# A change to a kernel

A Trainium2 kernel in raw Bass. Each change is traced through the code before it is run; then its result is given, and at the end why.

## The reference

~~~python
import numpy as np
import jax
import jax.numpy as jnp
def _softmax(x, axis=-1):
    return jax.nn.softmax(x, axis=axis)
def _gelu(x):
    return jax.nn.gelu(x, approximate=True)
def _silu(x):
    return jax.nn.silu(x)
def _sigmoid(x):
    return jax.nn.sigmoid(x)
def _layernorm(x, axis=-1, eps=1e-05):
    m = jnp.mean(x, axis=axis, keepdims=True)
    v = jnp.var(x, axis=axis, keepdims=True)
    return (x - m) / jnp.sqrt(v + eps)
def _scatter_add(tgt, idx, src, axis=0):
    return tgt.at[idx].add(src)
def _segment_sum(src, seg, n):
    return jax.ops.segment_sum(src, seg, n)
kernel_name = 'mk_macaron_d1_jaxref_r4_f77b80'
def setup_inputs(seed: int=0):
    np.random.seed(seed)
    _w = jnp.asarray
    def _L0_attn_setup():
        import jax, jax.numpy as jnp
        import numpy as np
        B, S, D = (4, 512, 256)
        KD, VD = (256, 256)
        key = jax.random.key(seed)
        ks = jax.random.split(key, 9)
        sc_in = 1.0 / np.sqrt(D)
        sc_v = 1.0 / np.sqrt(VD)
        return {'x': jax.random.normal(ks[0], (B, S, D), dtype=jnp.float32), 'Wq': jax.random.normal(ks[1], (KD, D), dtype=jnp.float32) * sc_in, 'bq': jax.random.normal(ks[2], (KD,), dtype=jnp.float32) * 0.01, 'Wk': jax.random.normal(ks[3], (KD, D), dtype=jnp.float32) * sc_in, 'bk': jax.random.normal(ks[4], (KD,), dtype=jnp.float32) * 0.01, 'Wv': jax.random.normal(ks[5], (VD, D), dtype=jnp.float32) * sc_in, 'bv': jax.random.normal(ks[6], (VD,), dtype=jnp.float32) * 0.01, 'Wo': jax.random.normal(ks[7], (D, VD), dtype=jnp.float32) * sc_v, 'bo': jax.random.normal(ks[8], (D,), dtype=jnp.float32) * 0.01}
    _L0_attn_in = _L0_attn_setup()
    def _L0_ffn_setup():
        import jax, jax.numpy as jnp
        import numpy as np
        B, S, D = (4, 512, 256)
        P = 9
        DM = D // 4
        EPS = 1e-05
        def _mix(x, mix_kernel):
            xp = jnp.pad(x, ((0, 0), (1, 1), (0, 0)))
            return mix_kernel[0] * xp[:, :-2] + mix_kernel[1] * xp[:, 1:-1] + mix_kernel[2] * xp[:, 2:]
        def _layernorm(h, gamma, beta):
            mu = jnp.mean(h, axis=-1, keepdims=True)
            var = jnp.var(h, axis=-1, keepdims=True)
            return (h - mu) * jax.lax.rsqrt(var + EPS) * gamma + beta
        key = jax.random.key(seed)
        ks = jax.random.split(key, 12)
        sc_in = 1.0 / np.sqrt(D)
        sc_mid = 1.0 / np.sqrt(DM)
        return {'x': jax.random.normal(ks[0], (B, S, D), dtype=jnp.float32), 'mix_kernel': jax.random.normal(ks[1], (3, D), dtype=jnp.float32) * 0.5, 'W1': jax.random.normal(ks[2], (P, D, DM), dtype=jnp.float32) * sc_in, 'b1': jnp.zeros((P, DM), dtype=jnp.float32), 'W2': jax.random.normal(ks[3], (P, DM, D), dtype=jnp.float32) * sc_mid, 'b2': jnp.zeros((P, D), dtype=jnp.float32), 'Wo1': jax.random.normal(ks[4], (D, DM), dtype=jnp.float32) * sc_in, 'bo1': jnp.zeros((DM,), dtype=jnp.float32), 'Wo2': jax.random.normal(ks[5], (DM, P), dtype=jnp.float32) * sc_mid, 'bo2': jnp.zeros((P,), dtype=jnp.float32), 'gamma': jnp.ones((D,), dtype=jnp.float32), 'beta': jnp.zeros((D,), dtype=jnp.float32)}
    _L0_ffn_in = _L0_ffn_setup()
    _d = {'L0_attn_x': _L0_attn_in['x'], 'L0_attn_Wq': _L0_attn_in['Wq'], 'L0_attn_bq': _L0_attn_in['bq'], 'L0_attn_Wk': _L0_attn_in['Wk'], 'L0_attn_bk': _L0_attn_in['bk'], 'L0_attn_Wv': _L0_attn_in['Wv'], 'L0_attn_bv': _L0_attn_in['bv'], 'L0_attn_Wo': _L0_attn_in['Wo'], 'L0_attn_bo': _L0_attn_in['bo'], 'L0_ffn_mix_kernel': _L0_ffn_in['mix_kernel'], 'L0_ffn_W1': _L0_ffn_in['W1'], 'L0_ffn_b1': _L0_ffn_in['b1'], 'L0_ffn_W2': _L0_ffn_in['W2'], 'L0_ffn_b2': _L0_ffn_in['b2'], 'L0_ffn_Wo1': _L0_ffn_in['Wo1'], 'L0_ffn_bo1': _L0_ffn_in['bo1'], 'L0_ffn_Wo2': _L0_ffn_in['Wo2'], 'L0_ffn_bo2': _L0_ffn_in['bo2'], 'L0_ffn_gamma': _L0_ffn_in['gamma'], 'L0_ffn_beta': _L0_ffn_in['beta']}
    _x0 = _d['L0_attn_x']
    _d['L0_attn_x'] = jax.random.normal(jax.random.fold_in(jax.random.key(seed), 1), (2, 4096, 256), dtype=_x0.dtype)
    del _x0
    return _d
def reference(L0_attn_x, L0_attn_Wq, L0_attn_bq, L0_attn_Wk, L0_attn_bk, L0_attn_Wv, L0_attn_bv, L0_attn_Wo, L0_attn_bo, L0_ffn_mix_kernel, L0_ffn_W1, L0_ffn_b1, L0_ffn_W2, L0_ffn_b2, L0_ffn_Wo1, L0_ffn_bo1, L0_ffn_Wo2, L0_ffn_bo2, L0_ffn_gamma, L0_ffn_beta):
    def _L0_attn_ref(x, Wq, bq, Wk, bk, Wv, bv, Wo, bo):
        import jax, jax.numpy as jnp
        import numpy as np
        B, S, D = (4, 512, 256)
        KD, VD = (256, 256)
        q = jnp.einsum('bsd,kd->bsk', x, Wq) + bq
        k = jnp.einsum('bsd,kd->bsk', x, Wk) + bk
        v = jnp.einsum('bsd,vd->bsv', x, Wv) + bv
        scores = jnp.einsum('bqk,bsk->bqs', q, k) / jnp.sqrt(jnp.float32(KD))
        sign_mask = jnp.sign(scores)
        sign_mask = sign_mask + (sign_mask == 0).astype(jnp.float32)
        seq = scores.shape[-1]
        causal = jnp.tril(jnp.ones((seq, seq), dtype=bool))
        masked = jnp.where(causal, scores * sign_mask, -jnp.inf)
        weights = jax.nn.softmax(masked, axis=2)
        out = jnp.einsum('bqs,bsv->bqv', weights, v)
        return jnp.einsum('bqv,dv->bqd', out, Wo) + bo
    def _L0_ffn_ref(x, mix_kernel, W1, b1, W2, b2, Wo1, bo1, Wo2, bo2, gamma, beta):
        import jax, jax.numpy as jnp
        import numpy as np
        B, S, D = (4, 512, 256)
        P = 9
        DM = D // 4
        EPS = 1e-05
        def _mix(x, mix_kernel):
            xp = jnp.pad(x, ((0, 0), (1, 1), (0, 0)))
            return mix_kernel[0] * xp[:, :-2] + mix_kernel[1] * xp[:, 1:-1] + mix_kernel[2] * xp[:, 2:]
        def _layernorm(h, gamma, beta):
            mu = jnp.mean(h, axis=-1, keepdims=True)
            var = jnp.var(h, axis=-1, keepdims=True)
            return (h - mu) * jax.lax.rsqrt(var + EPS) * gamma + beta
        x_mixed = _mix(x, mix_kernel)
        h = jnp.einsum('bsd,pdm->bspm', x_mixed, W1) + b1
        stacked_paths = jnp.einsum('bspm,pmd->bspd', h, W2) + b2
        scores = jnp.tanh(x_mixed @ Wo1 + bo1) @ Wo2 + bo2
        idx = jnp.argmax(scores, axis=-1)
        weights = jax.nn.one_hot(idx, P, dtype=stacked_paths.dtype)
        collapsed = jnp.einsum('bspd,bsp->bsd', stacked_paths, weights)
        return _layernorm(x + collapsed, gamma, beta)
    x = L0_attn_x
    x = x + 0.5 * _L0_ffn_ref(_layernorm(x, axis=-1), L0_ffn_mix_kernel, L0_ffn_W1, L0_ffn_b1, L0_ffn_W2, L0_ffn_b2, L0_ffn_Wo1, L0_ffn_bo1, L0_ffn_Wo2, L0_ffn_bo2, L0_ffn_gamma, L0_ffn_beta)
    x = x + _L0_attn_ref(_layernorm(x, axis=-1), L0_attn_Wq, L0_attn_bq, L0_attn_Wk, L0_attn_bk, L0_attn_Wv, L0_attn_bv, L0_attn_Wo, L0_attn_bo)
    x = x + 0.5 * _L0_ffn_ref(_layernorm(x, axis=-1), L0_ffn_mix_kernel, L0_ffn_W1, L0_ffn_b1, L0_ffn_W2, L0_ffn_b2, L0_ffn_Wo1, L0_ffn_bo1, L0_ffn_Wo2, L0_ffn_bo2, L0_ffn_gamma, L0_ffn_beta)
    return x
_drawn_inputs = setup_inputs
def setup_inputs(seed=0):
    import zlib
    import numpy as np
    out = dict(_drawn_inputs(seed))
    spreads = {'L0_ffn_b1': (0.0, 0.1),
     'L0_ffn_b2': (0.0, 0.1),
     'L0_ffn_bo1': (0.0, 0.1),
     'L0_ffn_bo2': (0.0, 0.1),
     'L0_ffn_gamma': (1.0, 0.2),
     'L0_ffn_beta': (0.0, 0.1)}
    factors = {'L0_attn_bq': 47.499, 'L0_attn_bk': 30.766, 'L0_attn_bv': 2.688, 'L0_attn_bo': 3.399}
    for name, (base, spread) in spreads.items():
        noise = np.random.default_rng([zlib.crc32(name.encode()), seed]).standard_normal(out[name].shape)
        drawn = base * np.exp(spread * noise) if base else spread * noise
        out[name] = jnp.asarray(drawn.astype(out[name].dtype))
    for name, factor in factors.items():
        out[name] = (out[name] * factor).astype(out[name].dtype)
    return out
~~~

## The kernel

This version passes the check below. Parts that the changes do not touch are left out, as marked.

~~~python
import concourse.bass as bass
from concourse import mybir
from contextlib import ExitStack
F32 = mybir.dt.float32
F16 = mybir.dt.float16
ALU = mybir.AluOpType
ACT = mybir.ActivationFunctionType
AX = mybir.AxisListType
P = 128
B, S, D = 2, 4096, 256
NP, DM = 9, 64
DC = D // P
TT = 512
SUB = TT // P
NTT = B * S // TT
NT = S // TT
HC = (DM + NP * DM) // P
EPS = 1e-5
XS = 64.0
WS = 64.0
QS = 32.0
BETA = 1.0 / 16
# ... lines 23 to 29 stand in the diff
            gamma, beta, out):
    x1 = nc.dram_tensor("x1_scratch", (B, S, D), F32, kind="Internal").ap()
    x2 = nc.dram_tensor("x2_scratch", (B, S, D), F32, kind="Internal").ap()
    def tiles(a):
        return a.rearrange("b (t u p) d -> (b t) p u d", u=SUB, p=P)
    x_t, x1_t, x2_t, out_t = tiles(x), tiles(x1), tiles(x2), tiles(out)
    ctx = ExitStack()
    with ctx:
        def sb(name, shape, dt=F32):
            return ctx.enter_context(nc.sbuf_tensor(name, shape, dt))
        def sem(name):
            return ctx.enter_context(nc.semaphore(name))
# ... lines 42 to 54 left out
        X = f1.take(NT * SUB * D)
        NTC = S + 2
        nT = f1.take(DC * NTC)
        Ns = f1.take(SUB * D)
# ... lines 59 to 73 left out
        w1_s = f1.take(DC * HC * P)
        w2_s = f1.take(HC * D)
# ... lines 76 to 91 left out
        rows_in = [ring[:, (RING * SUB * TT) - (i + 1) * SUB * D:(RING * SUB * TT) - i * SUB * D] for i in range(EARLY)]
# ... lines 93 to 97 left out
        w1_hi = sb("w1_hi", [P, DC, HC * P], F16)
        w1_lo = sb("w1_lo", [P, DC, HC * P], F16)
        w2_hi = sb("w2_hi", [P, HC, D], F16)
        w2_lo = sb("w2_lo", [P, HC, D], F16)
        wqk_hi = sb("wqk_hi", [P, DC, D], F16)
        wqk_lo = sb("wqk_lo", [P, DC, D], F16)
        wvo = sb("wvo", [P, DC, D + 8])
# ... lines 105 to 107 left out
        kmix = sb("kmix", [P, DC, 3])
        gamma_b = sb("gamma_b", [P, D])
        beta_b = sb("beta_b", [P, D])
# ... lines 111 to 119 left out
        oh_t = sb("oh_t", [NP, TT], F16)
        r_max = sb("r_max", [P, SUB])
# ... lines 122 to 133 stand in the diff
        ps_oh = PS[:, 7, TT // 2:].bitcast(F16)
        ps_s, ps_u, ps_x = PS[:, 0:4, :], PS[:, 4:6, :], PS[:, 6:8, :]
        waited = sem("waited")
        phase_done, weights_in, w2_cleared = sem("phase_done"), sem("weights_in"), sem("w2_cleared")
        attention_weights_in = sem("attention_weights_in")
# ... lines 139 to 145 stand in the diff
        r_neg, r_shift, z_done = sem("r_neg"), sem("r_shift"), sem("z_done")
        a_stat, a_var, a_eps, a_rstd, a_neg, a_part, a_shift, a_done = (
            sem("a_" + s) for s in ("stat", "var", "eps", "rstd", "neg", "part", "shift", "done"))
        nT_psum, nT_done, edges_set = sem("nT_psum"), sem("nT_done"), sem("edges_set")
        xa_done, mix_part, mix_done = sem("xa_done"), sem("mix_part"), sem("mix_done")
        xhi_done, xlo_done = sem("xhi_done"), sem("xlo_done")
        h_psum, hb_done, tanh_done = sem("h_psum"), sem("hb_done"), sem("tanh_done")
        route_psum, route_step, oh_done = sem("route_psum"), sem("route_step"), sem("oh_done")
        ohT_psum, ohT_done, mask_psum = sem("ohT_psum"), sem("ohT_done"), sem("mask_psum")
        hm_done, hhi_done, hlo_done = sem("hm_done"), sem("hhi_done"), sem("hlo_done")
        o_psum, y_done, xb_done, x1_done, stored = (sem("o_psum"), sem("y_done"), sem("xb_done"), sem("x1_done"),
                                                    sem("stored"))
        a_hi, a_lo, aT_psum, aT_hi, aT_lo = sem("a_hi"), sem("a_lo"), sem("aT_psum"), sem("aT_hi"), sem("aT_lo")
        q_psum, q_hi_done, spare_free = sem("q_psum"), sem("q_hi_done"), [sem("spare_free0"), sem("spare_free1")]
        s_psum, abs_done, tri_done, max_done = sem("s_psum"), sem("abs_done"), sem("tri_done"), sem("max_done")
        maxT_psum, maxrow_psum = sem("maxT_psum"), sem("maxrow_psum")
        sub_done, exp_done, phi_done, plo_done = sem("sub_done"), sem("exp_done"), sem("phi_done"), sem("plo_done")
        pv_done, u_done, out_psum, rden_done = sem("pv_done"), sem("u_done"), sem("out_psum"), sem("rden_done")
        a_first, a_in = [sem(f"a_first{i}") for i in range(EARLY)], sem("a_in")
        xr_in, xr_bo, x2_done, x2_stored = sem("xr_in"), sem("xr_bo"), sem("x2_done"), sem("x2_stored")
        block = ctx.enter_context(nc.Block())
        LOADS, ATTENTION_LOADS = 15, 8
        POOL_CONSTS = NP + 9
# ... lines 169 to 177 stand in the diff
        def within(eng, value, largest):
            if isinstance(value, int):
                return value
            return eng.snap(nc.s_assert_within(value, 0, largest, skip_runtime_bounds_check_because="loop bounds"))
# ... lines 182 to 200 left out
        def is_int(j, value):
            return isinstance(j, int) and j == value
        def cols(a, at, n):
            return a[:, bass.ds(at, n)]
        def rows4(a):
            return a.rearrange("p (u d) -> p u d", u=SUB)
        def dram_tile(a, i):
            return a[bass.ds(i, 1)].rearrange("a p u d -> p (a u) d")
# ... lines 209 to 222 left out
        def over_turns(eng, turn):
            for t in range(-AHEAD, 1):
                turn(t)
            with eng.Fori(1, NTT - AHEAD) as t:
# ... lines 227 to 232 stand in the diff
        def _(sp):
            def load(dst, src, columns=False):
                sp.dma_start(dst, src, allow_slow_non_contiguous=columns).then_inc(weights_in, 16)
# ... lines 236 to 266 left out
            def ffn(ph, src, dst):
                g0 = ph * NTT
                def load_rows(t):
# ... lines 270 to 274 left out
                    if not is_int(n, 0):
                        wait_apart(sp, x_in, 16 * n)
                    sp.dma_start(rows4(at), dram_tile(src, t)).then_inc(x_in, 16)
                def store(t):
                    wait_apart(sp, x1_done, g0 + t + 2)
                    wait_apart(sp, stored, 16 * (g0 + t + NT))
# ... lines 281 to 287 stand in the diff
                store(0)
                load_rows(NT)
                with sp.Fori(1, NTT - NT) as t:
                    store(t)
                    load_rows(t + NT)
# ... lines 293 to 307 stand in the diff
                    sp.dma_start(rows4(xr), dram_tile(x1_t, s)).then_inc(xr_in, 16)
                def store(j):
# ... lines 310 to 318 stand in the diff
                store(0)
                load_residual(1)
                for t in range(EARLY + 1, NT):
                    sp.wait_ge(aT_lo, DC * (b * NT + t) + DC)
                    sp.wait_ge(a_lo, b * NT + t)
# ... lines 324 to 335 left out
                sp.wait_ge(x2_stored, 16 * NT * (b + 1) + 1)
            sp.sem_inc(x2_stored, 1)
            sp.sem_inc(stored, 16 * NT)
# ... lines 339 to 345 stand in the diff
        def _(pool):
            g = nc.gpsimd
# ... lines 348 to 372 left out
            def norm_scale(value, i, sems, scale=1.0):
                var_ready, eps_done, rstd_done, neg_done, shift_done = sems
                inverse_root(var_ready, eps_done, rstd_done, i, value, scale)
                g.tensor_scalar(neg[:, i, :], mv[:, i, :, 0], -1.0, None, ALU.mult).then_inc(neg_done, 1)
                wait_apart(pool, neg_done, value)
                pool.wait_ge(rstd_done, value)
                g.tensor_tensor(shift[:, i, :], neg[:, i, :], rstd[:, i, :], ALU.mult).then_inc(shift_done, 1)
            def ffn(ph):
# ... lines 381 to 387 stand in the diff
                        norm_scale(value, 0, (r_var, r_eps, r_rstd, r_neg, r_shift))
                    if is_tile(t - 1) and not is_int(t, NTT):
                        pool.wait_ge(z_done, value)
                        g.tensor_tensor(rows4(z), rows4(z), gamma_b[:, :].unsqueeze(1).to_broadcast([P, SUB, D]),
                                        ALU.mult).then_inc(r_mid, 1)
                        pool.wait_ge(r_mid, value)
                        pool.wait_ge(xb_done, value)
                        g.tensor_tensor(cols(N, at, SUB * D), z, xb, ALU.add).then_inc(x1_done, 1)
                    if is_tile(t):
                        pool.wait_ge(x1_done, g0 + t + 1)
                        g.tensor_tensor(rows4(xb), rows4(cols(X, slot(t) * SUB * D, SUB * D)),
# ... lines 399 to 407 stand in the diff
                    if t >= 2:
                        pool.wait_ge(a_done, b * NT + (t - 1 if t < EARLY else t))
                    value = b * NT + t + 1
                    norm_scale(value, i, (a_var, a_eps, a_rstd, a_neg, a_part), scale=XS)
                    wait_apart(pool, a_part, value)
                    g.tensor_scalar(shift[:, i, :], shift[:, i, :], XS * BETA, None, ALU.add).then_inc(a_shift, 1)
                def key_low(t):
                    pool.wait_ge(a_hi, b * NT + t + 1)
                    g.tensor_tensor(cols(KV_lo, t * SUB * D, SUB * D), rows_in[t], cols(KV_hi, t * SUB * D, SUB * D),
                                    ALU.subtract).then_inc(a_lo, 1)
                def residual(j):
                    s = b * NT + j
# ... lines 420 to 430 stand in the diff
                residual(1)
                for t in range(EARLY, NT):
                    key_scale(t, 2)
                    key_low(t)
                    residual(t - EARLY + 2)
                with pool.Fori(NT - EARLY + 2, NT) as j:
                    residual(j)
# ... lines 438 to 491 stand in the diff
            dve.sem_inc(aT_lo, DC)
            dve.sem_inc(plo_done, 2)
            dve.sem_inc(spare_free[0], 1)
            dve.sem_inc(spare_free[1], 1)
            def row_sums(src, at, i, stat_done):
                for u in range(SUB):
                    ins = v.bn_stats(st[:, i, u, :], cols(src, at + u * D, D))
                ins.then_inc(stat_done, 1)
            def row_moments(i, stat_done, var_done, value):
                wait_apart(dve, stat_done, value)
                for u in range(SUB):
                    ins = v.bn_aggr(mv[:, i, u, :], st[:, i, u, :])
                ins.then_inc(var_done, 1)
            def ffn(ph):
# ... lines 506 to 509 left out
                v.memset(hb[0:DM, 0:TT], XS).then_inc(edges_set, 1)
                dve.wait_ge(edges_set, ph + 1)
                def input_sums(t):
                    if isinstance(t, int) and t <= AHEAD:
# ... lines 514 to 524 stand in the diff
                                           scalar=kmix[:, c, 0:1], in1=cols(xa, c * TT, TT), op0=ALU.mult, op1=ALU.add)\
                        .then_inc(mix_part, 1)
                def mixed_behind(t, c):
                    dve.wait_ge(mix_part, DC * (g0 + t) + c + 1)
                    v.scalar_tensor_tensor(out=cols(xm, c * TT, TT), in0=cols(nT, c * NTC + slot(t) * TT + 2, TT),
                                           scalar=kmix[:, c, 2:3], in1=cols(xm, c * TT, TT), op0=ALU.mult, op1=ALU.add)\
                        .then_inc(mix_done, 1)
# ... lines 532 to 576 left out
                def masked_low(t, c):
                    dve.wait_ge(hhi_done, HC * (g0 + t) + c + 1)
                    v.tensor_tensor(cols(hlo, c * TT, TT), cols(hm, (c % 2) * TT, TT), cols(hhi, c * TT, TT),
                                    ALU.subtract).then_inc(hlo_done, 1)
                def turn(t):
# ... lines 582 to 588 stand in the diff
                        masked(t, 2)
                        masked_low(t, 1)
# ... lines 591 to 616 left out
                    if choice:
                        masked(t + 1, 0)
                        masked(t + 1, 1)
# ... lines 620 to 626 stand in the diff
                    .then_inc(r_mid, 1)
                dve.wait_ge(r_mid, g0 + NTT)
                v.tensor_tensor(cols(N, slot(NTT - 1) * SUB * D, SUB * D), z, xb, ALU.add).then_inc(x1_done, 1)
            def attention(b):
                def key_stats(t, i):
                    if isinstance(t, int) and t < EARLY:
                        dve.wait_ge(a_first[t], 16 * b + 16)
# ... lines 634 to 706 left out
                def step(j):
# ... lines 708 to 710 left out
                    def first(i):
# ... lines 712 to 731 left out
                    if more:
                        group((j + 1, 0, False), None, first)
                    over_pairs(dve, j, lambda m: group((j + 1, m + 1, False) if more else None, (j, m, False),
                                                       first_pair if is_int(m, 0) else lambda i: None))
# ... lines 736 to 744 stand in the diff
                    key_lows(t)
# ... lines 746 to 749 left out
                key_lows(EARLY - 1)
                over_steps(dve, step)
                for u in range(SUB):
                    output(b * NT + NT - 1, u)
# ... lines 754 to 760 stand in the diff
            a = nc.scalar
            act.sem_inc(nT_done, 1)
            act.sem_inc(hb_done, 2)
            act.sem_inc(abs_done, SUB)
            act.sem_inc(u_done, 1)
            def ffn(ph):
                g0 = ph * NTT
                def normalised(t):
                    if not is_int(t, 0):
                        act.wait_ge(n_kept, g0 + t)
# ... lines 771 to 781 stand in the diff
                    a.activation(cols(N, slot(t) * SUB * D, SUB * D), Ns, ACT.Copy).then_inc(n_kept, 1)
                def middle(t):
                    for c in range(DC):
                        if not is_int(t, 0):
                            act.wait_ge(mix_part, DC * (g0 + t))
                        act.wait_ge(nT_done, DC * (g0 + t) + c + 2)
                        a.activation(cols(xa, c * TT, TT), cols(nT, c * NTC + slot(t) * TT + 1, TT), ACT.Copy,
                                     scale=kmix[:, c, 1:2]).then_inc(xa_done, 1)
# ... lines 790 to 794 left out
                def hidden(t, c):
                    k = HC * (g0 + t) + c
                    act.wait_ge(h_psum, k + 1)
                    if c == 0:
                        a.activation(th[0:DM, :], ps_h[0:DM, 0, :], ACT.Tanh, bias=bo1c[:, :], scale=1.0 / (XS * WS))\
                            .then_inc(tanh_done, 1)
                    if not is_int(t, 0):
                        act.wait_ge(hm_done, k - HC + 3)
                    rows = slice(DM if c == 0 else 0, P)
                    a.activation(hb[rows, c * TT:(c + 1) * TT], ps_h[rows, c % 2, :], ACT.Identity,
                                 bias=b1c[rows, c:c + 1], scale=1.0 / WS).then_inc(hb_done, 1)
# ... lines 806 to 808 left out
                def masked_high(t, c):
                    act.wait_ge(hm_done, HC * (g0 + t) + c + 3)
                    a.activation(cols(hhi, c * TT, TT), cols(hm, (c % 2) * TT, TT), ACT.Copy).then_inc(hhi_done, 1)
                def normal(t):
                    act.wait_ge(x1_done, g0 + t + 1)
                    act.wait_ge(r_shift, g0 + t + 1)
                    for u in range(SUB):
                        ins = a.activation(cols(z, u * D, D), cols(y, u * D, D), ACT.Identity,
                                           bias=shift[:, 0, u:u + 1], scale=rstd[:, 0, u:u + 1])
# ... lines 818 to 830 stand in the diff
                    if mix:
                        middle(t + 2)
                    if second:
# ... lines 834 to 859 stand in the diff
                    rows = rows_in[t if isinstance(t, int) else NT - 1]
                    act.wait_ge(a_shift, b * NT + t + 1)
                    for u in range(SUB):
                        ins = a.activation(cols(rows, u * D, D), cols(rows, u * D, D), ACT.Identity,
                                           bias=shift[:, i, u:u + 1], scale=rstd[:, i, u:u + 1])
# ... lines 865 to 877 left out
                def q_high(j, c):
                    act.wait_ge(q_psum, DC * (b * NT + j) + c + 1)
                    a.activation(cols(q_hi, (j & 1) * (DC * TT) + c * TT, TT), ps_x[:, c, :], ACT.Copy,
                                 scale=QS / (XS * WS)).then_inc(q_hi_done, 1)
                def absolute(i, diagonal, before, ring_m):
                    lo = i * P if diagonal else 0
                    act.wait_ge(s_psum, before + i + 1)
                    a.activation(cols(ring, ring_m + i * TT + lo, TT - lo), ps_s[:, i, lo:], ACT.Abs,
                                 scale=1.0 / (QS * XS * D ** 0.5)).then_inc(abs_done, 1)
# ... lines 887 to 918 left out
                def step(j):
# ... lines 920 to 923 left out
                    def first(i):
# ... lines 925 to 948 left out
                    over_pairs(act, j, lambda m: group((j + 1, m + 1, False) if more else None,
                                                       (j + 1, m + 2, False) if more else None,
                                                       (j, m, False), first_pair if is_int(m, 0) else lambda i: None))
                    if has_o(j):
                        group((j + 1, j, False) if more else None, (j + 1, j + 1, True) if more else None,
# ... lines 954 to 966 stand in the diff
                group(None, (0, 0, True), None, lambda i: None)
                absolute(SUB - 1, True, blocks(act, b, 0, 0), ring_at(act, 0, 0))
                key_highs(EARLY - 1)
                group(None, (1, 0, False), None, lambda i: None)
                over_steps(act, step)
                weighted(NT - 1)
# ... lines 973 to 979 stand in the diff
            t_ = nc.tensor
# ... lines 981 to 989 left out
            def transpose_rows(dst, rows, c):
                for u in range(SUB):
                    ins = t_.transpose(dst[:, u * P:(u + 1) * P], cols(rows, u * D + c * P, P), ident[:, :])
                return ins
            def fold():
                pe.wait_ge(attention_weights_in, 16 * ATTENTION_LOADS)
                for c in range(DC):
                    for d in range(DC):
                        ins = t_.transpose(PS[:, 6, d * D + c * P:d * D + (c + 1) * P],
                                           wo_s[:, c * D + d * P:c * D + (d + 1) * P], ident[:, :])
                ins.then_inc(woT_psum, 1)
                pe.wait_ge(folded, 3 * DC)
                wq_f, wk_f, wv_f = (wqkv_s[:, i * DC * D:(i + 1) * DC * D] for i in range(3))
                for d in range(DC):
                    for c in range(DC):
                        ins = t_.matmul(PS[:, d, 0:D], wq_f[:, c * D + d * P:c * D + (d + 1) * P],
                                        wk_f[:, c * D:(c + 1) * D], start=c == 0, stop=c == DC - 1)
                ins.then_inc(wqk_psum, 1)
                pe.wait_ge(woT_done, 1)
                for d in range(DC):
                    for c in range(DC):
                        ins = t_.matmul(PS[:, 2 + d, 0:D], wv_f[:, c * D + d * P:c * D + (d + 1) * P],
                                        wo_t[:, c * D:(c + 1) * D], start=c == 0, stop=c == DC - 1)
                ins.then_inc(wvo_psum, 1)
            pe.sem_inc(pv_done, SUB)
            pe.wait_ge(pool_const, POOL_CONSTS)
            def ffn(ph):
                g0 = ph * NTT
# ... lines 1018 to 1025 stand in the diff
                    x_at = (t & 1) * (DC * TT)
                    split_product(ps_h[:, c % 2, :],
                                  [((w1_hi[:, d, c * P:(c + 1) * P], w1_lo[:, d, c * P:(c + 1) * P]),
                                    (cols(xhi, x_at + d * TT, TT), cols(xlo, x_at + d * TT, TT)))
                                   for d in range(DC)], True, True).then_inc(h_psum, 1)
# ... lines 1031 to 1035 left out
                def choice(t):
                    pe.wait_ge(oh_done, g0 + t + 1)
                    for u in range(SUB):
                        ins = t_.transpose(ps_oh[0:NP, u * P:(u + 1) * P], oh[:, u, :], ident16[:, :])
                    ins.then_inc(ohT_psum, 1)
# ... lines 1041 to 1047 left out
                def path(t, c):
                    if c == 0:
                        pe.wait_ge(y_done, 2 * (g0 + t) + 2)
                    pe.wait_ge(hlo_done, HC * (g0 + t) + c + 1)
                    for u in range(SUB):
                        at = c * TT + u * P
                        ins = split_product(ps_o[:, u // 2, (u % 2) * D:(u % 2 + 1) * D],
                                            [((cols(hhi, at, P), cols(hlo, at, P)), (w2_hi[:, c, :], w2_lo[:, c, :]))],
                                            c == 0 and u % 2 == 0, c == HC - 1, skip=True)
                    if c == HC - 1:
                        ins.then_inc(o_psum, 1)
# ... lines 1059 to 1064 stand in the diff
                        hidden(t + 1, 0)
                    if second:
# ... lines 1067 to 1072 left out
                    if first:
                        route(t + 1)
                        hidden(t + 1, 2)
# ... lines 1076 to 1094 stand in the diff
                    if second:
                        path(t, 4)
# ... lines 1097 to 1099 left out
            def attention(b):
# ... lines 1101 to 1156 left out
                def step(j):
# ... lines 1158 to 1204 left out
                    if is_int(j, 0):
                        keys_wait(EARLY - 1)
                        pe.wait_ge(a_lo, b * NT + EARLY)
                    elif isinstance(j, int) and j >= EARLY:
                        pe.wait_ge(a_lo, b * NT + j + 1)
                    wait_apart(pe, u_done, s + 1)
                    over_pairs(pe, j, lambda m: group((j + 1, m + 2, False) if has_next(j, 1) else None,
                                                      (j, m, False), first_pair if is_int(m, 0) else lambda i: None))
# ... lines 1213 to 1219 stand in the diff
                    for c in range(DC):
                        keys(t, c, key_bank(t))
# ... lines 1222 to 1224 left out
                keys_wait(EARLY - 2)
# ... lines 1226 to 1231 left out
                for u in range(SUB):
                    output(b * NT + NT - 1, b * SPARE + SPARE, u)
# ... lines 1234 to 1240 stand in the diff
        "L0_ffn_bo1", "L0_ffn_Wo2", "L0_ffn_bo2", "L0_ffn_gamma", "L0_ffn_beta"]
def kernel(**inputs):
# ... lines 1243 to 1255 left out
~~~

## The check

Each version is built for the chip and then run in the instruction-level simulator with its race detector on. The run must end, and the outputs must be finite and agree with the reference within bounds. A version can fail by a data race, a semaphore race, a deadlock, NaN or inf, wrong values, a read of memory that it has not written, or a refusal by the build. The simulator fills memory that was never written with NaN and refuses most reads of bytes that still belong to an earlier tile. The race detector takes semaphore waits and drains, with what follows from them, as order. Queue order serves between TensorE's matmuls and transposes, except in the row-tile case below; on another engine it does not order a compute instruction's write after an earlier compute instruction's read, whatever the distance. It also counts as data races, when nothing orders them, two engines on one PSUM bank and 32-partition quadrant, reads included; two matmuls from different row tiles of one tiling mode into one bank and quadrant; and two Pool instructions in which different Q7 cores both read or both write the same 16 partitions, the cores being counted from each operand's start partition. A wait on an engine's compute instruction covers its earlier compute instructions. Most reads of SBUF or PSUM bytes last written under another tensor's name are refused, padding included.

## Change 1, to the kernel above

~~~diff
--- before.py
+++ after.py
@@ -23,7 +23,7 @@
 P_LOG = 8.317766166719343
 MASKED = -1e30
 AHEAD = 5
-FIRST = 2
+SETS = 4
 EARLY = 5
 RING = 10
 def macaron(nc, x, Wq, bq, Wk, bk, Wv, bv, Wo, bo, mix, W1, b1, W2, b2, Wo1, bo1, Wo2, bo2,
@@ -122,12 +122,12 @@
         r_eq = sb("r_eq", [P, SUB, NP])
         r_pr = sb("r_pr", [P, SUB, NP])
         r_top = sb("r_top", [P, SUB])
-        st = sb("st", [P, 4, SUB, 6])
-        mv = sb("mv", [P, 4, SUB, 2])
-        rstd = sb("rstd", [P, 4, SUB])
-        veps = sb("veps", [P, 4, SUB])
-        neg = sb("neg", [P, 4, SUB])
-        shift = sb("shift", [P, 4, SUB])
+        st = sb("st", [P, SETS, SUB, 6])
+        mv = sb("mv", [P, SETS, SUB, 2])
+        rstd = sb("rstd", [P, SETS, SUB])
+        veps = sb("veps", [P, SETS, SUB])
+        neg = sb("neg", [P, SETS, SUB])
+        shift = sb("shift", [P, SETS, SUB])
         PS = ctx.enter_context(nc.psum_tensor("PS", [P, 8, TT], F32))
         ps_h, ps_m, ps_o, ps_n = PS[:, 0:2, :], PS[:, 2:4, :], PS[:, 4:6, :], PS[:, 6, :]
         ps_route = PS[:, 7, 0:SUB * 16].rearrange("p (u e) -> p u e", u=SUB)[:, :, 0:NP]
@@ -139,7 +139,7 @@
         pool_const, fold_step, folded, woT_psum = sem("pool_const"), sem("fold_step"), sem("folded"), sem("woT_psum")
         woT_done, wqk_psum, wvo_psum = sem("woT_done"), sem("wqk_psum"), sem("wvo_psum")
         x_first, x_in = [sem(f"x_first{i}") for i in range(AHEAD + 1)], sem("x_in")
-        weights_ready = sem("weights_ready")
+        kmix_ready, weights_ready = sem("kmix_ready"), sem("weights_ready")
         n_stat, n_var, n_eps, n_rstd, n_neg, n_shift, n_done, n_kept = (
             sem("n_" + s) for s in ("stat", "var", "eps", "rstd", "neg", "shift", "done", "kept"))
         r_stat, r_var, r_eps, r_rstd, r_mid = (sem("r_" + s) for s in ("stat", "var", "eps", "rstd", "mid"))
@@ -169,9 +169,9 @@
         def wait_apart(eng, semaphore, value):
             eng.wait_ge(semaphore, value)
             eng.sem_inc(waited, 1)
-        def barrier(eng, k):
+        def barrier(eng):
             eng.drain().then_inc(phase_done, 1)
-            wait_apart(eng, phase_done, 5 * k)
+            wait_apart(eng, phase_done, 5)
         def slot(t):
             return t & (NT - 1)
         BLOCKS = SUB * NT * (NT + 1) // 2
@@ -227,6 +227,13 @@
                 turn(t)
             for t in range(NTT - AHEAD, NTT + 1):
                 turn(t)
+        def early(t):
+            return isinstance(t, int) and t < AHEAD
+        def rows_set(t):
+            return 3 if early(t) and t % 2 == 1 else 1
+        def rows_bank(t, c):
+            return PS[:, 4, :] if early(t) and t < AHEAD - 1 and c == 1 else ps_n
+        FOLD_STEPS = 4 + 2 * DC
         def is_tile(t):
             return not isinstance(t, int) or 0 <= t < NTT
         @block.sync
@@ -281,7 +288,7 @@
                     sp.dma_start(dram_tile(dst, t), rows4(cols(N, slot(t) * SUB * D, SUB * D))).then_inc(stored, 16)
                 for t in range(NT):
                     load_rows(t)
-                    if t == 1 and ph == 0:
+                    if t == 2 and ph == 0:
                         load_weights()
                 if ph == 0:
                     load_attention_weights()
@@ -293,15 +300,16 @@
                 with sp.Fori(NTT - NT, NTT - 1) as t:
                     store(t)
                 if ph == 0:
+                    sp.wait_ge(mix_done, DC * NTT)
+                    sp.wait_ge(n_kept, NTT)
                     load_first_keys(0)
                 store(NTT - 1)
             def load_first_keys(b):
-                for t in range(FIRST):
+                for t in range(EARLY):
                     sp.dma_start(rows4(rows_in[t]), dram_tile(x1_t, b * NT + t)).then_inc(a_first[t], 16)
             def attention(b):
                 def load_keys(t):
-                    sp.dma_start(rows4(rows_in[t]), dram_tile(x1_t, b * NT + t))\
-                        .then_inc(a_first[t] if t < EARLY else a_in, 16)
+                    sp.dma_start(rows4(rows_in[t]), dram_tile(x1_t, b * NT + t)).then_inc(a_in, 16)
                 def load_residual(j):
                     s = b * NT + j
                     sp.wait_ge(x2_stored, 16 * s + 1)
@@ -310,9 +318,6 @@
                     s = b * NT + j
                     sp.wait_ge(x2_done, SUB * s + SUB)
                     sp.dma_start(dram_tile(x2_t, s), rows4(xr)).then_inc(x2_stored, 16)
-                barrier(sp, 1 + b)
-                for t in range(FIRST, EARLY):
-                    load_keys(t)
                 sp.wait_ge(stored, 16 * (NTT + NT))
                 load_keys(EARLY)
                 load_residual(0)
@@ -339,7 +344,7 @@
             ffn(0, x_t, x1_t)
             for b in range(B):
                 attention(b)
-            barrier(sp, 1 + B)
+            barrier(sp)
             ffn(1, x2_t, out_t)
             sp.wait_ge(stored, 16 * (2 * NTT + NT))
         @block.gpsimd
@@ -381,7 +386,7 @@
                 g0 = ph * NTT
                 def turn(t):
                     if ph == 0 and is_int(t, 0):
-                        wait_apart(pool, weights_ready, 1)
+                        wait_apart(pool, weights_ready, 2)
                     if is_tile(t - 1):
                         value = g0 + t
                         at = slot(t - 1) * SUB * D
@@ -399,9 +404,12 @@
                                         beta_b[:, :].unsqueeze(1).to_broadcast([P, SUB, D]), ALU.add)\
                             .then_inc(xb_done, 1)
                     if is_tile(t + AHEAD):
-                        if not is_int(t, -AHEAD):
+                        if early(t + AHEAD):
+                            if t + AHEAD >= 2:
+                                pool.wait_ge(n_done, g0 + t + AHEAD - 1)
+                        else:
                             pool.wait_ge(n_done, g0 + t + AHEAD)
-                        norm_scale(g0 + t + AHEAD + 1, 1, (n_var, n_eps, n_rstd, n_neg, n_shift))
+                        norm_scale(g0 + t + AHEAD + 1, rows_set(t + AHEAD), (n_var, n_eps, n_rstd, n_neg, n_shift))
                 over_turns(pool, turn)
             def attention(b):
                 def key_scale(t, i):
@@ -420,11 +428,10 @@
                     pool.wait_ge(xr_in, 16 * s + 16)
                     g.tensor_tensor(rows4(xr), rows4(xr), bo_b[:, :].unsqueeze(1).to_broadcast([P, SUB, D]),
                                     ALU.add).then_inc(xr_bo, 1)
-                for t in range(FIRST):
+                for t in range(EARLY):
                     key_scale(t, 2 + t % 2)
-                barrier(pool, 1 + b)
-                for t in range(FIRST, EARLY):
-                    key_scale(t, 2 + t % 2)
+                pool.wait_ge(x1_done, NTT + 1)
+                pool.wait_ge(pv_done, b * BLOCKS + SUB)
                 for t in range(EARLY):
                     key_low(t)
                 residual(0)
@@ -438,54 +445,59 @@
             ffn(0)
             with pool.Fori(0, B) as b:
                 attention(b)
-            barrier(pool, 1 + B)
+            barrier(pool)
             ffn(1)
         @block.vector
         def _(dve):
             v = nc.vector
             v.memset(w2_s[:, 0:D], 0.0).then_inc(w2_cleared, 1)
-            def prepare():
+            def prepare_first():
+                w1h, w1l = (w[:, :, :].rearrange("p a b -> p (a b)") for w in (w1_hi, w1_lo))
                 dve.wait_ge(weights_in, 16 * LOADS)
-                w1h, w1l, w2h, w2l = (w[:, :, :].rearrange("p a b -> p (a b)") for w in (w1_hi, w1_lo, w2_hi, w2_lo))
-                v.tensor_scalar(kmix[:, :, :], kmix[:, :, :], XS, None, ALU.mult)
-                v.tensor_scalar(w1h, w1_s, WS, None, ALU.mult)
-                v.tensor_scalar(w2h, w2_s, WS, None, ALU.mult).then_inc(fold_step, 1)
+                v.tensor_scalar(kmix[:, :, :], kmix[:, :, :], XS, None, ALU.mult).then_inc(kmix_ready, 1)
+                v.tensor_scalar(w1h, w1_s, WS, None, ALU.mult).then_inc(fold_step, 1)
                 v.tensor_scalar(b1c[:, 1:HC], b1_s[:, 1:HC], XS, None, ALU.mult)
                 v.tensor_scalar(b1c[DM:P, 0:1], b1_s[DM:P, 0:1], XS, None, ALU.mult)
-                v.tensor_scalar(gamma_b[:, :], gamma_b[:, :], 0.5, None, ALU.mult)
-                v.tensor_scalar(beta_b[:, :], beta_b[:, :], 0.5, None, ALU.mult)
                 dve.wait_ge(pool_const, POOL_CONSTS)
                 v.tensor_copy(ident16[:, :], ident[:, :])
                 dve.wait_ge(fold_step, 1)
-                v.scalar_tensor_tensor(out=w1l, in0=w1_s, scalar=WS, in1=w1h, op0=ALU.mult, op1=ALU.subtract)
+                v.scalar_tensor_tensor(out=w1l, in0=w1_s, scalar=WS, in1=w1h, op0=ALU.mult, op1=ALU.subtract)\
+                    .then_inc(weights_ready, 1)
+                dve.wait_ge(kmix_ready, 1)
+            def prepare_second():
+                w2h, w2l = (w[:, :, :].rearrange("p a b -> p (a b)") for w in (w2_hi, w2_lo))
+                v.tensor_scalar(w2h, w2_s, WS, None, ALU.mult).then_inc(fold_step, 1)
+                v.tensor_scalar(gamma_b[:, :], gamma_b[:, :], 0.5, None, ALU.mult)
+                v.tensor_scalar(beta_b[:, :], beta_b[:, :], 0.5, None, ALU.mult)
+                dve.wait_ge(fold_step, 2)
                 v.scalar_tensor_tensor(out=w2l, in0=w2_s, scalar=WS, in1=w2h, op0=ALU.mult, op1=ALU.subtract)\
                     .then_inc(weights_ready, 1)
-                dve.wait_ge(weights_ready, 1)
-            def fold():
+            def fold_biases():
                 dve.wait_ge(attention_weights_in, 16 * ATTENTION_LOADS)
                 v.tensor_reduce(off_s[:, 0:3 * DC], wqkv_s.rearrange("p (i d) -> p i d", d=D), AX.X, ALU.add)
                 v.tensor_scalar(bqkv_s[:, 0:3 * DC], bqkv_s[:, 0:3 * DC], 1.0 / (D * BETA), None, ALU.mult)\
                     .then_inc(fold_step, 1)
-                dve.wait_ge(fold_step, 2)
+                dve.wait_ge(fold_step, 3)
                 v.scalar_tensor_tensor(out=off_s[:, 0:3 * DC], in0=off_s[:, 0:3 * DC], scalar=-1.0 / D,
                                        in1=bqkv_s[:, 0:3 * DC], op0=ALU.mult, op1=ALU.add).then_inc(fold_step, 1)
-                dve.wait_ge(fold_step, 3)
+                dve.wait_ge(fold_step, 4)
                 for i in range(3 * DC):
                     v.tensor_scalar(cols(wqkv_s, i * D, D), cols(wqkv_s, i * D, D), off_s[:, i:i + 1], None, ALU.add)\
                         .then_inc(folded, 1)
                 v.memset(wvo[:, :, D:D + 8], 1.0 / (D * BETA))
+            def fold_products():
                 dve.wait_ge(woT_psum, 1)
                 v.tensor_copy(wo_t, PS[:, 6, :]).then_inc(woT_done, 1)
                 dve.wait_ge(wqk_psum, 1)
                 for c in range(DC):
                     v.tensor_scalar(wqk_hi[:, c, :], PS[:, c, 0:D], WS, None, ALU.mult).then_inc(fold_step, 1)
-                dve.wait_ge(fold_step, 3 + DC)
+                dve.wait_ge(fold_step, 4 + DC)
                 for c in range(DC):
                     v.scalar_tensor_tensor(out=wqk_lo[:, c, :], in0=PS[:, c, 0:D], scalar=WS, in1=wqk_hi[:, c, :],
                                            op0=ALU.mult, op1=ALU.subtract)
                 dve.wait_ge(wvo_psum, 1)
                 for c in range(DC):
-                    v.tensor_copy(wvo[:, c, 0:D], PS[:, 2 + c, 0:D])
+                    v.tensor_copy(wvo[:, c, 0:D], PS[:, 2 + c, 0:D]).then_inc(fold_step, 1)
             dve.sem_inc(x1_done, 1)
             dve.sem_inc(y_done, 2)
             dve.sem_inc(hm_done, 2)
@@ -514,11 +526,14 @@
                         dve.wait_ge(x_first[t], 16 * (ph + 1))
                     else:
                         dve.wait_ge(x_in, 16 * (ph * (NTT - AHEAD - 1) + t - AHEAD))
-                    if not is_int(t, 0):
+                    if early(t):
+                        if t >= 2:
+                            dve.wait_ge(n_shift, g0 + t - 1)
+                    else:
                         dve.wait_ge(n_shift, g0 + t)
-                    row_sums(X, slot(t) * SUB * D, 1, n_stat)
+                    row_sums(X, slot(t) * SUB * D, rows_set(t), n_stat)
                 def input_moments(t):
-                    row_moments(1, n_stat, n_var, g0 + t + 1)
+                    row_moments(rows_set(t), n_stat, n_var, g0 + t + 1)
                 def mixed_before(t, c):
                     dve.wait_ge(xa_done, DC * (g0 + t) + c + 1)
                     v.scalar_tensor_tensor(out=cols(xm, c * TT, TT), in0=cols(nT, c * NTC + slot(t) * TT, TT),
@@ -582,7 +597,11 @@
                     second, choice, mix, normal = is_tile(t), is_tile(t + 1), is_tile(t + 2), is_tile(t - 1)
                     rows = is_tile(t + AHEAD)
                     if ph == 0 and is_int(t, -2):
-                        prepare()
+                        prepare_first()
+                    if ph == 0 and is_int(t, -1):
+                        prepare_second()
+                    if ph == 0 and is_int(t, NTT - 2):
+                        fold_biases()
                     if normal:
                         result(t - 1)
                     if second:
@@ -620,7 +639,7 @@
                         masked_low(t + 1, 0)
                 over_turns(dve, turn)
                 if ph == 0:
-                    fold()
+                    fold_products()
                 dve.wait_ge(z_done, g0 + NTT)
                 dve.wait_ge(xb_done, g0 + NTT)
                 v.tensor_tensor(rows4(z), rows4(z), gamma_b[:, :].unsqueeze(1).to_broadcast([P, SUB, D]), ALU.mult)\
@@ -736,9 +755,8 @@
                     if has_o(j):
                         group((j + 1, j, False) if more else None, (j, j - 1, False), last_pair)
                     group((j + 1, j + 1, True) if more else None, (j, j, True), diagonal)
-                for t in range(FIRST):
+                for t in range(2):
                     key_stats(t, 2 + t % 2)
-                barrier(dve, 1 + b)
                 for t in range(EARLY - 1):
                     if t + 2 < EARLY:
                         key_stats(t + 2, 2 + t % 2)
@@ -754,7 +772,7 @@
             ffn(0)
             with dve.Fori(0, B) as b:
                 attention(b)
-            barrier(dve, 1 + B)
+            barrier(dve)
             ffn(1)
         @block.scalar
         def _(act):
@@ -771,11 +789,11 @@
                     act.wait_ge(n_shift, g0 + t + 1)
                     for u in range(SUB):
                         ins = a.activation(cols(Ns, u * D, D), cols(X, slot(t) * SUB * D + u * D, D), ACT.Identity,
-                                           bias=shift[:, 1, u:u + 1], scale=rstd[:, 1, u:u + 1])
+                                           bias=shift[:, rows_set(t), u:u + 1], scale=rstd[:, rows_set(t), u:u + 1])
                     ins.then_inc(n_done, 1)
                 def transposed(t, c):
                     act.wait_ge(nT_psum, DC * (g0 + t) + c + 1)
-                    a.activation(cols(nT, c * NTC + slot(t) * TT + 1, TT), ps_n, ACT.Copy).then_inc(nT_done, 1)
+                    a.activation(cols(nT, c * NTC + slot(t) * TT + 1, TT), rows_bank(t, c), ACT.Copy).then_inc(nT_done, 1)
                 def keep(t):
                     act.wait_ge(n_done, g0 + t + 1)
                     act.wait_ge(stored, 16 * (g0 + t) + 16)
@@ -818,13 +836,12 @@
                     ins.then_inc(z_done, 1)
                 def turn(t):
                     if ph == 0 and is_int(t, -2):
+                        wait_apart(act, kmix_ready, 1)
+                    if ph == 0 and is_int(t, -1):
                         wait_apart(act, weights_ready, 1)
                     second, first, mix = is_tile(t), is_tile(t + 1), is_tile(t + 2)
                     if first:
                         hidden(t + 1, 0)
-                    if is_tile(t + 4):
-                        normalised(t + 4)
-                    if first:
                         hidden(t + 1, 1)
                     if second:
                         masked_high(t, 2)
@@ -834,26 +851,28 @@
                         masked_high(t, 3)
                     if first:
                         hidden(t + 1, 2)
+                    if is_tile(t + 4):
+                        normalised(t + 4)
                     if is_tile(t - 1):
                         normal(t - 1)
                     if second:
                         masked_high(t, 4)
-                    if is_tile(t + 4):
-                        transposed(t + 4, 0)
                     if first:
                         hidden(t + 1, 3)
                         one_hot(t + 1)
+                    if is_tile(t + 4):
+                        transposed(t + 4, 0)
                     if mix:
                         x_high(t + 2)
+                    if first:
+                        hidden(t + 1, 4)
                     if is_tile(t + 4):
                         transposed(t + 4, 1)
                     if first:
-                        hidden(t + 1, 4)
+                        masked_high(t + 1, 0)
+                        masked_high(t + 1, 1)
                     if is_tile(t + 4):
                         keep(t + 4)
-                    if first:
-                        masked_high(t + 1, 0)
-                        masked_high(t + 1, 1)
                 over_turns(act, turn)
             def attention(b):
                 def key_rows(t, i):
@@ -954,13 +973,13 @@
                               (j, j - 1, False), last_pair)
                     group((j + 1, j + 1, True) if more else None, (j + 2, 0, False) if more2 else None,
                           (j, j, True), lambda i: None)
-                for t in range(FIRST):
+                for t in range(2):
                     key_rows(t, 2 + t % 2)
-                barrier(act, 1 + b)
                 for t in range(EARLY - 1):
                     key_highs(t)
                     if t + 2 < EARLY:
                         key_rows(t + 2, 2 + t % 2)
+                act.wait_ge(stored, 16 * (NTT + NT))
                 for j in range(2):
                     for c in range(DC):
                         q_high(j, c)
@@ -973,7 +992,7 @@
             ffn(0)
             with act.Fori(0, B) as b:
                 attention(b)
-            barrier(act, 1 + B)
+            barrier(act)
             ffn(1)
         @block.tensor
         def _(pe):
@@ -1018,8 +1037,8 @@
                 def transposed(t, c):
                     k = DC * (g0 + t) + c
                     pe.wait_ge(n_done, g0 + t + 1)
-                    pe.wait_ge(nT_done, k + 1)
-                    transpose_rows(ps_n, Ns, c).then_inc(nT_psum, 1)
+                    pe.wait_ge(nT_done, k if early(t) and t < AHEAD - 1 and c == 1 else k + 1)
+                    transpose_rows(rows_bank(t, c), Ns, c).then_inc(nT_psum, 1)
                 def hidden(t, c):
                     k = HC * (g0 + t)
                     pe.wait_ge(hb_done, k + (2, 1, 3, 4, 5)[c])
@@ -1059,6 +1078,8 @@
                 def turn(t):
                     if ph == 0 and is_int(t, -1):
                         wait_apart(pe, weights_ready, 1)
+                    if ph == 0 and is_int(t, 0):
+                        wait_apart(pe, weights_ready, 2)
                     second, first = is_tile(t), is_tile(t + 1)
                     if first:
                         pe.wait_ge(xlo_done, DC * (g0 + t + 1) + DC)
@@ -1076,19 +1097,19 @@
                     if second:
                         path(t, 1)
                         mask(t, 4)
+                    if first:
+                        hidden(t + 1, 3)
+                    if second:
+                        path(t, 2)
                     if is_tile(t + 4):
                         transposed(t + 4, 0)
                     if first:
-                        hidden(t + 1, 3)
-                    if second:
-                        path(t, 2)
+                        choice(t + 1)
+                        hidden(t + 1, 4)
+                    if second:
+                        path(t, 3)
                     if is_tile(t + 4):
                         transposed(t + 4, 1)
-                    if first:
-                        choice(t + 1)
-                        hidden(t + 1, 4)
-                    if second:
-                        path(t, 3)
                     if first:
                         mask(t + 1, 0)
                         mask(t + 1, 1)
@@ -1213,7 +1234,11 @@
                     if has_o(j):
                         group((j + 1, j + 1, True) if has_next(j, 1) else None, (j, j - 1, False), last_pair)
                     group((j + 2, 0, False) if has_next(j, 2) else None, (j, j, True), diagonal)
-                barrier(pe, 1 + b)
+                pe.wait_ge(y_done, 2 * NTT + 2)
+                pe.wait_ge(fold_step, FOLD_STEPS)
+                pe.wait_ge(abs_done, b * BLOCKS + SUB)
+                pe.wait_ge(u_done, b * NT + 1)
+                pe.wait_ge(x2_stored, 16 * (b * NT) + 1)
                 for t in range(EARLY - 1):
                     if t >= 2:
                         keys_wait(t - 2)
@@ -1234,7 +1259,7 @@
             ffn(0)
             with pe.Fori(0, B) as b:
                 attention(b)
-            barrier(pe, 1 + B)
+            barrier(pe)
             ffn(1)
 _INS = ["L0_attn_x", "L0_attn_Wq", "L0_attn_bq", "L0_attn_Wk", "L0_attn_bk", "L0_attn_Wv", "L0_attn_bv", "L0_attn_Wo",
         "L0_attn_bo", "L0_ffn_mix_kernel", "L0_ffn_W1", "L0_ffn_b1", "L0_ffn_W2", "L0_ffn_b2", "L0_ffn_Wo1",
~~~

### Trace

1. The hunks, in order:
- `FIRST` goes and `SETS = 4` arrives. The statistics tiles keep their shapes.
- `kmix_ready` is new.
- `barrier(eng)` waits for 5 only once, before `ffn(1)`.
- `rows_set`, `rows_bank` and `FOLD_STEPS` are new: set 3 serves tiles 1 and 3, and bank 4 serves the second transpose of tiles 0 to 3.
- SP: weights load after row tile 2. Five first key tiles load after `mix_done` and `n_kept`.
- Pool: `weights_ready` 2 and new `n_done` values. The barrier becomes `x1_done` and `pv_done`.
- Vector: preparation is split in two, and the fold is split in two.
- Scalar: order within a turn, and `stored` replaces the barrier.
- Tensor: transposes move later, and five waits replace the barrier.

2. `fold_step` is counted. `prepare_first` gives 1 (w1h). `prepare_second` gives 2 and waits for 2. `fold_biases` gives 3, waits 3, gives 4, waits 4. `fold_products` adds DC=2, waits `4 + DC` = 6, and its two copies into `wvo` make 8. `FOLD_STEPS = 4 + 2 * DC` = 8. All the increments are Vector's, in queue order, so no wait has two possible sources.

3. Do readers of prepared weights wait enough?
- `middle(0)` runs at Scalar turn -2 behind `kmix_ready` 1. Vector itself waits for that at the end of `prepare_first`.
- `hidden(0, c)` runs at turn -1. PE and Scalar wait for `weights_ready` 1, whose increment follows w1h, b1c and the ident16 copy.
- `path(0, c)` reads w2 at turn 0, behind 2.
- Pool reads beta_b at turn 0 and gamma_b at turn 1, behind 2.
- Vector's last gamma_b read follows the waits for `fold_step` 4 and `xb_done`.

Every printed reader is covered. w2_s is now read at turn -1. Whether it shares bytes with a buffer written in that turn depends on the left-out layout lines.

4. Statistics sets: tiles 0 to 5 use sets 1, 3, 1, 3, 1, 1. Vector, tile 2, waits `n_shift` >= g0+1, so tile 0's moments have been consumed. Tile 3 waits 2, tile 4 waits 3, tile 5 waits 5 (tile 4). Pool, writing rstd and shift for tile 2, waits `n_done` >= g0+1, that is, Scalar has read tile 0. Tile 4 waits 3. Tile 5 waits 5, so tile 4 was read. Inside `Fori`, `early` is false and set 1 serves. The smallest dynamic tile is 5 for the normalisation and 6 for the sums, and `early` needs `t < AHEAD`, so it never gives one tile two sets. At `ffn(1)` the barrier orders reuse of sets 1 and 3. Each reuse closes.

5. Bank 4: the transposes of tiles 0 to 3, c=1, run at turns -4 to -1. `nT_done` starts at 1. For k = 2t+1 the PE waits for k, so k-1 copies are done, among them k-2, bank 4's earlier copy. A ps_n transpose still waits k+1, so every earlier copy is done. Could `path(0, 0)` write bank 4 while Scalar copies tile 3's transpose? The path waits for `hlo_done` HC*g0+1. That comes from `masked_low(0, 0)`, which waits for `hhi_done` of `masked_high(0, 0)`. On Scalar that instruction now stands after `transposed(t + 4, 1)` in turn -1, and a wait on an engine's compute instruction covers its earlier compute instructions. The move closes the conflict. The path's first matmul carries a start flag, which by the Trainium skill's PSUM page clears the bank's bits, so the transpose leaves no accumulation.

6. Deadlock in a middle turn. PE: `hidden(t+1, 3)`, `path(t, 2)`, `transposed(t+4, 0)`, `choice(t+1)`, `hidden(t+1, 4)`, `path(t, 3)`, `transposed(t+4, 1)`, masks. Scalar: `masked_high(t, 3)`, `hidden(t+1, 2)`, `normalised(t+4)`, `normal(t-1)`, `masked_high(t, 4)`, `hidden(t+1, 3)`, `one_hot`, `transposed(t+4, 0)`, `x_high`, `hidden(t+1, 4)`, `transposed(t+4, 1)`, `masked_high(t+1, 0)`. `path(t, 2)` and `path(t, 3)` need high parts issued earlier. `transposed(t+4, 0)` on PE needs `normalised`, earlier on Scalar. `one_hot` needs `choice`, before which PE waits only for earlier Scalar work and Vector. `transposed(t+4, 1)` needs Scalar's copy 0, which is behind `one_hot`; `choice` has gone by then. The masks then free `masked_high(t+1, 0)`. Pool's `norm_scale(t+5)` needs `normalised(t+4)`, whose shift came one turn before. No cycle among the printed lines.

7. First keys at b=0: `load_first_keys(0)` follows `store(14)`, which waits `x1_done` >= 16. With the initial 1, tile 14's result is done. Tiles 0 to 4 of x1 are in DRAM: `store(14)` waits `stored` 16*(14+8), that is, 14 stores done beyond the initial 8. `mix_done` 32 and `n_kept` 16 end the uses of nT, xa and Ns. The exact overlap is left out.

8. First keys at b=1: the call's wait is in left-out lines. rows_in[0] and [1] fill ring slot 9; [2] and [3] slot 8; [4] half of slot 7. Step 7 of a batch holds groups 28 to 35, with group 28 in slot 8 and 29 in slot 9, and group 27 in slot 7, if positions restart per batch as `ring_at(act, 0, 0)` suggests. Groups are consumed in ascending order, so a wait sufficient for slot 9 covers the three extra tiles.

9. Removed barriers. PE: `y_done` 34 covers Vector's ps_o reads and the chain of ps_h and ps_m behind them. `fold_step` 8 covers fold reads of banks 0 to 3 and 6. At b=1, `abs_done` 144+4, `u_done` 9 and `x2_stored` 129 cover the earlier batch. Pool writes KV_lo behind `x1_done` 17 and `pv_done` b*144+4. SP leaves batch b only after `x2_stored` 16*8*(b+1)+1, so `load_keys(5)` follows it. Scalar's q_hi writes follow `stored` 384, reached by 8 initial and 16 stores. Scalar's first `key_highs` writes stand before that wait; their body and addresses are left out, and they depend on PE transposes if they read `aT_psum`.

10. `a_first[t]` gets 16 per batch, with the earlier wait passed before the next load. Set 2 or 3 at b=1, t=0 or 1: Vector waits for `a_first`, loaded after the ring use, so Scalar's last shift reads precede it. `phase_done` gets five increments and a wait for 5.

11. Forecast: a pass. The riskiest new access is the tile-3 transpose in bank 4 ahead of `path(0, 0)`, closed by `masked_high(t + 1, 0)` standing after `transposed(t + 4, 1)`. What stays open is overlap between attention buffers and the last FFN buffers, in unprinted lines; a data race there would be the first way to fail.

Verdict before the run: it passes the check (chance of passing: 71 in 100).

### Result

The version passed the check.

## Why change 1 passed

A near version gave wrong values:

~~~text
output 0 (2, 4096, 256): relative error 3.617e-02 (under 2e-2 is asked for); farthest at (0, 2636, 205): 1.9115409851074219 for -3.022055149078369
~~~

From that version to this one:

~~~diff
--- before.py
+++ after.py
@@ -229,5 +229,5 @@
                 turn(t)
         def early(t):
-            return isinstance(t, int) and t <= AHEAD
+            return isinstance(t, int) and t < AHEAD
         def rows_set(t):
             return 3 if early(t) and t % 2 == 1 else 1
~~~

The riskiest point is which statistics set a row tile uses, because three engines evaluate `rows_set(t)`, and Scalar reaches a given tile one turn after Vector and Pool. Vector and Pool handle tile t + AHEAD: `over_turns` unrolls turns -5 to 0, so they reach tile 5 with an int. Scalar's `normalised(t + 4)` reaches tile 4 at turn 0 and tile 5 only at turn 1, inside `eng.Fori(1, NTT - AHEAD)`, where t is no int and `rows_set` gives 1. The line `isinstance(t, int) and t < AHEAD` makes tile 5 use set 1 on all three engines.

With `t <= AHEAD`, Vector and Pool put tile 5's statistics into set 3, while Scalar still takes `shift` and `rstd` from set 1, which holds tile 4's. The semaphore waits still order every access, so no race is reported, only finite wrong values. The message fits: row 2636 lies in tile 5 of batch 0 (rows 2560 to 3071). The deciding rule comes from the code: a set chosen by a Python test must be the same in writer and reader.

The reuse of sets 1 and 3 by tiles 2 to 4 is held by the shifted waits on `n_shift` and `n_done`.

The trace in hindsight. Step 4 decided it: it listed the sets as 1, 3, 1, 3, 1, 1 and noted that the smallest dynamic tile is 5 for the normalisation and 6 for the sums, which is where the near version breaks. One remark in step 5 is false: it says that the move of `masked_high(t + 1, 0)` closes the conflict on bank 4, but the diff's old lines already had that call after `transposed(t + 4, 1)`, behind `keep(t + 4)`. The order that protects the bank was kept, not made, so the step's conclusion stands. Steps 3, 7, 8 and 9 rested partly on left-out lines: whether w2_s shares bytes with a live buffer, the overlap of the first key tiles, the ring position at the second batch (a guess from `ring_at(act, 0, 0)`), and the body of `key_highs`. The pass settles these for the simulator's run and race detector; the chip was not run.

To carry over. When a Python-level test on a loop index picks a buffer set, list for each engine the first tile it reaches inside the dynamic loop, and check that the test gives writer and reader the same set for the tile on that border.
